# A change to a kernel

A Trainium2 kernel in raw Bass for eight cores. Each change is traced through the code before it is run; then its result is given, and at the end why.

## The inputs

From the reference program:

~~~python
kernel_name = 'mk_conv_seq_d2_conv_nchw64_r2_8c1685'
~~~

The reference program's inputs, by name, type and shape, before any split over the cores:

~~~text
x: float32 [32, 32, 32, 32]
L0_conv_pe_g: float32 [32]
L0_conv_pe_b: float32 [32]
L0_conv_norm1_g: float32 [2, 32]
L0_conv_norm1_b: float32 [2, 32]
L0_conv_qkv_w: float32 [2, 32, 96]
L0_conv_qkv_b: float32 [2, 96]
L0_conv_proj_w: float32 [2, 32, 32]
L0_conv_proj_b: float32 [2, 32]
L0_conv_rpb: float32 [2, 225, 8]
L0_conv_norm2_g: float32 [2, 32]
L0_conv_norm2_b: float32 [2, 32]
L0_conv_fc1_w: float32 [2, 32, 64]
L0_conv_fc1_b: float32 [2, 64]
L0_conv_fc2_w: float32 [2, 64, 32]
L0_conv_fc2_b: float32 [2, 32]
L1_conv_Wg: float32 [16, 32]
L1_conv_bg: float32 [16]
L1_conv_Wz: float32 [32, 16]
L1_conv_bz: float32 [32]
~~~

## The kernel

This version passes the check below. Parts that the changes do not touch are left out, as marked.

~~~python
import itertools
from contextlib import ExitStack
import numpy as np
import concourse.bass as bass
from concourse import mybir
F32 = mybir.dt.float32
F32R = mybir.dt.float32r
ACT = mybir.ActivationFunctionType
ALU = mybir.AluOpType
AX_X = mybir.AxisListType.X
P = 128
CORES = 8
C, SIDE = 32, 32
QUAD = P // C
IMGS = QUAD
TOK = SIDE * SIDE
WS, SHIFT, NH = 8, 4, 8
HD = C // NH
WTOK = WS * WS
SCALE = HD ** -0.5
HID = 2 * C
CI = C // 2
EPS = 1e-5
HALF = 512
HALVES = TOK // HALF
UNITS0 = (SIDE // WS) * (SIDE // (2 * WS))
GCOL = 32
def shape_constants():
# ... lines 29 to 31 left out
    same = (p[:, None] // C == p[None, :] // C).astype(f)
# ... lines 33 to 42 left out
    cols["onehot"] = np.tile(np.eye(WTOK, dtype=f), (2, 2))
    cols["img4"] = (p[:, None] // C == np.arange(QUAD)[None]).astype(f)
    cols["head8"] = ((p[:, None] % C) // HD == np.arange(NH)[None]).astype(f)
    x = p % 32
    cols["jsel"] = ((x < 16)[:, None] & (x[:, None] % 8 // HD == np.arange(2)[None])).astype(f)
# ... lines 48 to 51 left out
    cols["sel"] = sel
    cols["hsel"] = (p[:, None] % NH == np.arange(NH)[None]).astype(f)
    ind = np.zeros((P, 4, 2, WTOK), f)
    for r in range(64):
        ind[r, r % 32 // NH, r // 32] = 1
    cols["ind"] = ind.reshape(P, 4 * P)
    cols["ident"] = np.eye(P, dtype=f)
    cols["shift"] = (p[:, None] == (p - x + 16 + x % 16)[None]).astype(f)
# ... lines 60 to 63 left out
    for t, differ in enumerate((dx, dy, dx | dy)):
        mask[:, t] = np.tile(np.where(differ, f(-100), f(0)), (2, 1))
# ... lines 66 to 70 left out
    cols["den"] = np.tile(p[:, None] % 32 == CI, (1, C)).astype(f)
    return beside(cols)
def beside(cols):
    at, spans = 0, {}
    for name, a in cols.items():
        spans[name] = (at, at + a.shape[1])
        at += a.shape[1]
    return np.concatenate(list(cols.values()), 1), spans
def window_pairs():
    y, x = np.divmod(np.arange(WTOK), WS)
    return (y[:, None] - y[None] + WS - 1) * (2 * WS - 1) + x[:, None] - x[None] + WS - 1
def lay_out(w):
    f = np.float32
    def images(a):
        return np.tile(a.reshape(C, -1), (QUAD, 1))
    cols = {"pe_g": images(w["pe_g"]), "pe_b": images(w["pe_b"])}
    for b in range(2):
        for name, key, at in (("n1g", "norm1_g", 0), ("n1b", "norm1_b", 0), ("n2g", "norm2_g", 0), ("n2b", "norm2_b", 0),
                              ("qb", "qkv_b", 0), ("kb", "qkv_b", C), ("vb", "qkv_b", 2 * C), ("pb", "proj_b", 0),
                              ("f2b", "fc2_b", 0), ("f1b0_", "fc1_b", 0), ("f1b1_", "fc1_b", C)):
# ... lines 91 to 107 left out
    by_key = table[:, :, pairs.T].transpose(0, 2, 1, 3)
    biases = np.stack([by_query, by_key], 1).reshape(2, 2, WTOK, NH * WTOK)
    return *beside(cols), biases
def build(nc, x, consts, spans, weights, places, biases, out):
    ctx = ExitStack()
    with ctx:
        def sb(name, shape, dt=F32, where=ctx):
            return where.enter_context(nc.sbuf_tensor(name, shape, dt))
        def sem(name):
            return ctx.enter_context(nc.semaphore(name))
        ps = ctx.enter_context(nc.psum_tensor("ps", [P, 8, HALF], F32))
        xa = sb("xa", [P, TOK])
        xb = sb("xb", [P, TOK])
        cst = sb("cst", [P, consts.shape[1]])
        def const(name):
            return cst[:, spans[name][0]:spans[name][1]]
        ident, centre = const("ident"), const("centre")
        img4, head8 = const("img4"), const("head8")
        mask = const("mask").rearrange("p (t m) -> p t m", t=3)
        wts = sb("wts", [P, weights.shape[1]])
        def v(name):
            return wts[:, places[name][0]:places[name][1]]
        bm1 = sb("bm1", [P, 2, NH, WTOK])
        bq0 = sb("bq0", [P, NH * WTOK])
        bmq = sb("bmq", [P, 4, NH, WTOK], F32R)
        bmk = sb("bmk", [P, 3, NH, WTOK])
        sc1 = sb("sc1", [P, 2, 3 * C])
        sc2 = sb("sc2", [P, 2, HID])
        wq = sb("wq", [P, 2, QUAD, C])
        wk = sb("wk", [P, 2, QUAD, C])
        wv = sb("wv", [P, 2, 2, 2, C])
        wp = sb("wp", [P, 2, 2, C])
        w1 = sb("w1", [P, 2, 2, QUAD, C])
        w2 = sb("w2", [P, 2, 2, QUAD, C])
        folds = sb("folds", [P, 2, 6])
        def fold(blk, c):
            return folds[:, blk, c:c + 1]
        wg1 = sb("wg1", [P, GCOL])
        wghi = sb("wghi", [P, GCOL], F32R)
        wglo = sb("wglo", [P, GCOL], F32R)
        wgt = sb("wgt", [P, GCOL])
        wgu = sb("wgu", [P, GCOL])
        gw = sb("gw", [P, GCOL], F32R)
        gv = sb("gv", [P, 2, 8, GCOL])
        xq = sb("xq", [P, 2 * IMGS, P])
        hi4 = sb("hi4", [P, TOK], F32R)
        lo4 = sb("lo4", [P, TOK], F32R)
        lop = sb("lop", [P, QUAD, TOK], F32R)
        rop = sb("rop", [P, QUAD, TOK], F32R)
        m16 = sb("m16", [P, 2, 8, 2])
        m8 = sb("m8", [P, 2, 4])
        cr = sb("cr", [4, 2, P], F32R)
        ys = sb("ys", [P, 2, HALF])
        nd2 = sb("nd2", [P, 2, 2 * P])
        rcp = sb("rcp", [P, 2, P])
        tmp = sb("tmp", [P, 2, P])
        res = sb("res", [P, 2, P // SIDE, SIDE])
        sq = sb("sq", [P, HALVES, HALF])
        sd = sb("sd", [P, HALVES, P])
        rs = sb("rs", [P, HALVES, P])
        warm = sb("warm", [P, 16])
        ge = sb("ge", [P, 2, 2, HALF])
        qm = sb("qm", [P, 2, 4, 2, WTOK], F32R)
        kbx = sb("kbx", [P, 2, 4, NH, WTOK], F32R)
        kd = sb("kd", [P, 2, 4, 2, WTOK])
        qx = sb("qx", [P, 2, 4, NH, WTOK])
        ind = sb("ind", [64, 4, P], F32R)
        vx = sb("vx", [P, 2, 4, NH, 32])
        hn = sb("hn", [P, TOK])
        hs = sb("hs", [P, 2, P])
        q32 = sb("q32", [P, 2, 2, WTOK])
        k32 = sb("k32", [P, 2, 2, WTOK])
        mxx = sb("mxx", [64, 2, NH, WTOK], F32R)
        mneg = sb("mneg", [P, 2, 32])
        ex = sb("ex", [P, 2, 4, HALF])
        e3 = ex[:].rearrange("p b t n -> p (b t) n")
        nd = sb("nd", [P, 2, 4, WTOK])
        rden = sb("rden", [P, 2, 4, WTOK])
        ots = sb("ots", [P, 2, 4, WTOK])
        s_const = sem("s_const")
        s_x = [sem(f"s_x{h}") for h in range(HALVES)]
        s_wts, s_rest, s_bm, s_biask, s_biasq = (
            sem("s_wts"), sem("s_rest"), sem("s_bm"), [sem(f"s_biask{b}") for b in range(2)],
            [sem(f"s_biasq{b}") for b in range(2)])
        p_set, p_mask, s_onehot, s_ind, s_gw, s_bq0, s_bk0 = [sem(n) for n in (
            "p_set", "p_mask", "s_onehot", "s_ind", "s_gw", "s_bq0", "s_bk0")]
        s_foldmm, s_fold, s_set = sem("s_foldmm"), sem("s_fold"), sem("s_set")
        s_wset = sem("s_wset")
        (s_cen, s_kept, s_sq, s_var, s_sd, s_rstd, s_bc, s_norm, s_aff, s_f1, s_gelu, s_f2, s_mres) = [
            [sem(f"s_{n}{h}") for h in range(HALVES)]
            for n in "cen kept sq var sd rstd bc norm aff f1 gelu f2 mres".split()]
        (a_hs, a_qk, a_v, a_q32, a_k32, a_qm, a_kb, a_kd, a_qx, a_vx, a_mx, a_red, a_mt, a_mxx, a_s, a_exp,
         a_pv, a_nd, a_den, a_rden, a_ots, a_pr, a_res, a_kbd) = [sem("a_" + n) for n in (
             "hs qk v q32 k32 qm kb kd qx vx mx red mt mxx s exp pv nd den rden ots pr res kbd".split())]
        (n_hi, n_lo, n_mx, n_red, n_m8, n_mt, n_cr, n_g, n_gv, n_s, n_exp, n_pv, n_y, n_z, n_nd, n_rcp, n_tmp,
         n_res, n_zero) = [sem("n_" + n) for n in (
             "hi lo mx red m8 mt cr g gv s exp pv y z nd rcp tmp res zero".split())]
        n_ops = [sem(f"n_ops{i}") for i in range(QUAD)]
        n_c = [sem(f"n_c{u}") for u in range(HALVES * IMGS)]
        n_first = [sem(f"n_first{n}") for n in range(2)]
        n_xq = [sem(f"n_xq{u}") for u in range(HALVES * IMGS)]
        n_out = [sem(f"n_out{n}") for n in range(2)]
        def after(eng, signal, count):
            if count > 0:
                eng.wait_ge(signal, count)
        def units(n, body):
            for i in range(n):
                body(i // 2, i % 2, lambda off: 0 <= i + off < n)
        varsel = const("varsel")
        spread = const("spread").rearrange("p (t n) -> p t n", t=QUAD)
        def half_cols(t, h):
            return t[:, h * HALF:(h + 1) * HALF]
        def turned(h):
            first = h * HALF + SHIFT * SIDE
            count = min(HALF, TOK - first)
            return [(first, count, 0)] + [(0, HALF - count, count)] * (count < HALF)
        def token_half(n, h):
            return turned(h) if n == 4 else [(h * HALF, HALF, 0)]
        def norm_banks(n, h):
            if h == 0 and n in (2, 4):
                return 1, 1, 1
            if (n, h) == (3, 1):
                return 6, 1, 1
            return 2 * h, 2 * h + 1, 4 + h
        def pcen(n, h):
            return ps[:, norm_banks(n, h)[0], :]
        def pvar(n, h):
            return ps[:, norm_banks(n, h)[1], 0:P]
        def pbc(n, h):
            return ps[:, norm_banks(n, h)[2], :]
        def centred(pe, n, h, src):
            for first, count, to in token_half(n, h):
                mm = nc.tensor.matmul(pcen(n, h)[:, to:to + count], centre, src[:, first:first + count], start=True, stop=True)
            mm.then_inc(s_cen[h], 1)
        def variances(pe, n, h):
            pe.wait_ge(s_sq[h], n + 1)
            for t in range(QUAD):
                mm = nc.tensor.matmul(pvar(n, h)[C * t:C * t + C], varsel, sq[:, h, t * P:(t + 1) * P],
                                      start=True, stop=True)
            mm.then_inc(s_var[h], 1)
        def factors(pe, n, h):
            pe.wait_ge(s_rstd[h], n + 1)
            for t in range(QUAD):
                mm = nc.tensor.matmul(pbc(n, h)[:, t * P:(t + 1) * P], spread[:, t], rs[:, h], start=True, stop=True)
            mm.then_inc(s_bc[h], 1)
        def keep_clock(bank, n):
            for _ in range(n):
                nc.tensor.matmul(ps[:, bank, 0:P], centre, centre, start=True, stop=True)
        def squares(act, n, h):
            act.wait_ge(s_cen[h], n + 1)
            nc.scalar.activation(sq[:, h], pcen(n, h), ACT.Square).then_inc(s_sq[h], 1)
        def deviations(act, n, h):
            act.wait_ge(s_var[h], n + 1)
            nc.scalar.activation(sd[:, h], pvar(n, h), ACT.Sqrt, bias=const("eps")).then_inc(s_sd[h], 1)
        def kept(act, n, h, dst):
            act.wait_ge(s_cen[h], n + 1)
            nc.scalar.activation(half_cols(dst, h), pcen(n, h), ACT.Copy).then_inc(s_kept[h], 1)
        def invert(dve, n, h):
            dve.wait_ge(s_sd[h], n + 1)
            nc.vector.reciprocal(rs[:, h], sd[:, h]).then_inc(s_rstd[h], 1)
        def normalised(dve, n, h, dst):
            dve.wait_ge(s_bc[h], n + 1)
            dve.wait_ge(s_kept[h], n + 1)
            nc.vector.tensor_tensor(half_cols(dst, h), half_cols(dst, h), pbc(n, h), ALU.mult).then_inc(s_norm[h], 1)
        def embedded(dve, h):
            dve.wait_ge(s_norm[h], 1)
            nc.vector.tensor_scalar(half_cols(xa, h), half_cols(xa, h), v("pe_g"), v("pe_b"),
                                    ALU.mult, ALU.add).then_inc(s_aff[h], 1)
        loads = itertools.count()
        def table(func):
            n = next(loads)
            nc.scalar.activation(warm[:, n:n + 1], const("eps"), func)
        def expand(pe, blk, h):
            pe.wait_ge(s_norm[h], 2 * blk + 3)
            for f in range(2):
                nc.tensor.matmul(ps[:, 2 * h + f, :], w1[:, blk, f].rearrange("p a b -> p (a b)"),
                                 half_cols(hn, h), start=True, stop=True).then_inc(s_f1[h], 1)
        def gelu(act, blk, h, f):
            act.wait_ge(s_f1[h], 2 * blk + f + 1)
            nc.scalar.activation(ge[:, h, f, :], ps[:, 2 * h + f, :], ACT.Gelu,
                                 bias=fold(blk, 4 + f)).then_inc(s_gelu[h], 1)
        def contract(pe, blk, h):
            pe.wait_ge(s_gelu[h], 2 * blk + 2)
            for f in range(2):
                mm = nc.tensor.matmul(ps[:, 4 + h, :], w2[:, blk, f].rearrange("p a b -> p (a b)"), ge[:, h, f, :],
                                      start=(f == 0), stop=(f == 1))
            mm.then_inc(s_f2[h], 1)
# ... lines 295 to 308 left out
        def strip(blk, it):
            if blk == 0:
                return [(0, WS, WS * it)]
            if it < SIDE // WS - 1:
                return [(0, WS, WS * it + SHIFT)]
            return [(0, SHIFT, SIDE - SHIFT), (SHIFT, SHIFT, 0)]
# ... lines 315 to 317 left out
        po = ps[:, 6, 0:256]
        pmt = ps[0:64, 7, 0:64]
        pdn = ps[:, 7, 64:320]
        ppr = ps[:, 7, 320:448].rearrange("p (w n) -> p w n", w=2)
        def bias_loads(u):
            return 16 * ((2, 2) if u < UNITS0 else (4, 6) if u < 2 * UNITS0 - 2 else (6, 10))[u % 2]
        def bias_query_loads(u):
            return 16 * ((0, 0) if u < UNITS0 else (2, 4) if u < 2 * UNITS0 - 2 else (4, 8))[u % 2]
        def pairs(tile, b, a):
            return tile[:, b].rearrange("p (w a) x n -> p w a x n", a=2)[:, :, a]
        def half_of(blk, u):
            return (u % UNITS0 // 2) // 2 if blk == 0 else min(u % UNITS0 // 2, 1)
        def att_tensor(pe, u0, n, mlp, ahead, src):
            blk = u0 // n
            def values(u, b, queries):
                pe.wait_ge(a_hs, u + 1)
                pe.wait_ge(a_q32, queries)
                after(pe, a_vx, u)
                for w in range(2):
                    for j in range(2):
                        mm = nc.tensor.matmul(ps[64 * j:64 * j + 64, 0, P + 64 * w:P + 64 * w + 64],
                                              hs[:, b, 64 * w:64 * w + 64], wv[:, u // UNITS0, j].rearrange("p a c -> p (a c)"),
                                              start=True, stop=True)
                mm.then_inc(a_v, 1)
            def queries_keys(u, b):
                pe.wait_ge(a_hs, u + 1)
                after(pe, a_q32, u)
                after(pe, a_k32, u)
                after(pe, a_vx, u - 1)
                nc.tensor.matmul(ps[:, 0, 0:P], wq[:, u // UNITS0].rearrange("p i c -> p (i c)"), hs[:, b, :], start=True, stop=True)
                nc.tensor.matmul(ps[:, 1, 0:P], wk[:, u // UNITS0].rearrange("p i c -> p (i c)"), hs[:, b, :],
                                 start=True, stop=True).then_inc(a_qk, 1)
            def max_scores(u, b, t):
                if t == 0:
                    pe.wait_ge(a_qm, u + 1)
                    pe.wait_ge(a_kb, u + 1)
                    after(pe, s_biask[b], bias_query_loads(u))
                after(pe, a_red, 4 * u + t - 1)
                nc.tensor.matmul(ps[:, 2 + t % 2, :], qm[:, b, t].rearrange("p j n -> p (j n)"),
                                 kbx[:, b, t].rearrange("p h m -> p (h m)"), start=True, stop=True).then_inc(a_mx, 1)
            def max_rows(u, b):
                pe.wait_ge(a_red, 4 * u + 4)
                after(pe, a_res, u - 2)
                after(pe, a_rden, u - 1)
                for j in range(2):
                    mm = nc.tensor.matmul(ps[32 * j:32 * j + 32, 7, 0:64], mneg[:, b, :],
                                          ident[:, 64 * j:64 * j + 64], start=True, stop=True)
                mm.then_inc(a_mt, 1)
            def exp_scores(u, b, t):
# ... lines 367 to 374 left out
                if t == 0:
                    pe.wait_ge(a_mxx, u + 1)
                nc.tensor.matmul(o, ind[:, t], mxx[:, b].rearrange("p h n -> p (h n)"),
                                 start=False, stop=True).then_inc(a_s, 1)
            def sums(u, b):
# ... lines 380 to 389 left out
            def denominators(u, b):
                pe.wait_ge(a_nd, u + 1)
                after(pe, a_res, u)
                nc.tensor.matmul(pdn, const("shift"), nd[:, b].rearrange("p t n -> p (t n)"),
                                 start=True, stop=True).then_inc(a_den, 1)
            def project(u, b, later):
                pe.wait_ge(a_ots, u + 1)
                if later:
                    pe.wait_ge(a_mxx, u + 3)
                for a in range(2):
                    mm = nc.tensor.matmul(ppr[64 * a:64 * a + 64], wp[:, u // UNITS0].rearrange("p j c -> p (j c)"),
                                          ots[:, b].rearrange("p (w a) n -> p w a n", a=2)[:, :, a], start=True, stop=True)
                mm.then_inc(a_pr, 1)
# ... lines 403 to 473 left out
        def att_scalar(act, u0, n, mlp, ahead):
            blk = u0 // n
            def queries(u, b):
                act.wait_ge(a_qk, u + 1)
                after(act, a_qm, u - 1)
                after(act, a_qx, u - 1)
                nc.scalar.activation(q32[:, b], pq, ACT.Identity, bias=fold(u // UNITS0, 0)).then_inc(a_q32, 1)
            def max_queries(u, b):
                act.wait_ge(a_q32, u + 1)
                after(act, a_mx, 4 * u - 4)
                for a in range(2):
                    for j in range(2):
                        r = slice(64 * a + C * j, 64 * a + C * j + C)
                        op = nc.scalar.activation(pairs(qm, b, a)[r, :, j], q32[r, b], ACT.Copy)
                op.then_inc(a_qm, 1)
            def exp_keys(u, b):
                act.wait_ge(a_k32, u + 1)
                after(act, a_s, 4 * u - 4)
                for a in range(2):
                    for j in range(2):
                        r = slice(64 * a + C * j, 64 * a + C * j + C)
                        op = nc.scalar.activation(pairs(kd, b, a)[r, :, j], k32[r, b], ACT.Copy)
                op.then_inc(a_kd, 1)
            def exps(u, b, t):
                after(act, a_pv, u - 1)
                act.wait_ge(a_s, 4 * u + t + 1)
                nc.scalar.activation(ex[:, b, t, :], ps[:, 4 + t % 2, :], ACT.Exp).then_inc(a_exp, 1)
            def values(u, b):
                act.wait_ge(a_v, u + 1)
                after(act, a_pv, u - 1)
                for j in range(2):
                    r = slice(64 * j, 64 * j + 64)
                    for e in range(2):
                        at = 8 * e + HD * j
                        op = nc.scalar.activation(
                            vx[r, b].rearrange("p t (g e) c -> p t g e c", e=2)[:, :, :, e, at:at + HD],
                            pvv[r, :, :, e], ACT.Copy)
                op.then_inc(a_vx, 1)
            def sums_copy(u, b):
                act.wait_ge(a_pv, u + 1)
                after(act, a_ots, u - 1)
                nc.scalar.activation(nd[:, b].rearrange("p t n -> p (t n)"), po, ACT.Copy).then_inc(a_nd, 1)
            queries(u0, 0)
            values(u0, 0)
# ... lines 518 to 532 left out
                if inside(2) and not early:
                    max_queries(u + 2, k)
                exps(u, k, 1)
                if early:
                    queries(u + 2, k)
                    max_queries(u + 2, k)
                if u == u0 + n - 2:
                    table(ACT.Sqrt)
                    deviations(act, mlp, 0)
                if inside(-1):
                    sums_copy(u - 1, 1 - k)
                if inside(1):
                    values(u + 1, 1 - k)
                if u == u0 + n - 2:
                    table(ACT.Exp)
                exps(u, k, 2)
                exps(u, k, 3)
                if u == u0 + n - 3:
                    squares(act, mlp, 0)
                    kept(act, mlp, 0, hn)
            units(n, unit)
            table(ACT.Gelu)
            sums_copy(u0 + n - 1, 1)
            for f in range(2):
                gelu(act, blk, 0, f)
            table(ACT.Sqrt)
        def att_vector(dve, u0, n, tokens, mlp, ahead):
            rows = tokens[:].rearrange("p (y x) -> p y x", x=SIDE)
            blk = u0 // n
            def keys(u, b):
                dve.wait_ge(a_qk, u + 1)
                after(dve, a_kd, u - 1)
                after(dve, a_kb, u - 1)
                nc.vector.tensor_scalar(k32[:, b], pk, fold(u // UNITS0, 1), None, ALU.add).then_inc(a_k32, 1)
            def spread(u, b, a):
                if a == 0:
                    dve.wait_ge(a_q32, u + 1)
                    after(dve, a_s, 4 * u - 4)
                r = slice(64 * a, 64 * a + 64)
                op = nc.vector.tensor_tensor(
                    pairs(qx, b, a)[r], q32[r, b].unsqueeze(2).broadcast_to([64, 2, NH, WTOK]),
                    head8[r].unsqueeze(1).unsqueeze(3).broadcast_to([64, 2, NH, WTOK]), ALU.mult)
                if a == 1:
                    op.then_inc(a_qx, 1)
            def first_keys(u):
                dve.wait_ge(a_k32, u + 1)
                after(dve, a_mx, 4 * u)
                r = slice(64, P)
                nc.vector.tensor_tensor(
                    pairs(kbx, 0, 1)[r], k32[r, 0].unsqueeze(2).broadcast_to([64, 2, NH, WTOK]),
                    head8[r].unsqueeze(1).unsqueeze(3).broadcast_to([64, 2, NH, WTOK]), ALU.mult).then_inc(a_kbd, 1)
            def maxima(u, b, t):
                if t == 0:
                    after(dve, a_mt, u - 1)
                dve.wait_ge(a_mx, 4 * u + t + 1)
                nc.vector.tensor_reduce(mneg[:, b, NH * t:NH * t + NH],
                                        ps[:, 2 + t % 2, :].rearrange("p (h m) -> p h m", h=NH), AX_X, ALU.max,
                                        negate=True).then_inc(a_red, 1)
            def max_spread(u, b):
                dve.wait_ge(a_mt, u + 1)
                after(dve, a_s, 4 * u - 4)
                nc.vector.tensor_tensor(mxx[:, b], pmt.unsqueeze(1).broadcast_to([64, NH, WTOK]),
                                        const("hsel")[0:64].unsqueeze(2).broadcast_to([64, NH, WTOK]),
                                        ALU.mult).then_inc(a_mxx, 1)
            def reciprocals(u, b):
                dve.wait_ge(a_den, u + 1)
                after(dve, a_ots, u - 1)
                nc.vector.reciprocal(rden[:, b].rearrange("p t n -> p (t n)"), pdn).then_inc(a_rden, 1)
            def residual(u, b, it):
                dve.wait_ge(a_pr, u + 1)
                for w in range(2):
                    window = ppr[:, w, :].rearrange("p (r s) -> p r s", s=WS)
                    for r, count, y in strip(blk, it):
                        at = rows[:, y:y + count, 16 * b + 8 * w:16 * b + 8 * w + 8]
                        op = nc.vector.scalar_tensor_tensor(at, window[:, r:r + count], fold(blk, 3), at,
                                                            ALU.add, ALU.add)
                op.then_inc(a_res, 1)
            keys(u0, 0)
            ahead(0)
            first_keys(u0)
            spread(u0, 0, 0)
            keys(u0 + 1, 1)
            for t in range(4):
                maxima(u0, 0, t)
                if t == 1:
                    ahead(1)
            spread(u0, 0, 1)
            def unit(i, k, inside):
                u = u0 + 2 * i + k
                first, early = not inside(-1), not inside(-2)
                if inside(2) and not early:
                    keys(u + 2, k)
                max_spread(u, k)
                if first:
                    ahead(2)
                if not inside(1):
                    invert(dve, mlp, 0)
                if inside(1):
                    maxima(u + 1, 1 - k, 0)
                if first:
                    ahead(3)
                if inside(1):
                    maxima(u + 1, 1 - k, 1)
                if inside(1):
                    spread(u + 1, 1 - k, 0)
                if early:
                    keys(u + 2, k)
                if inside(-2):
                    residual(u - 2, k, i - 1)
                if inside(1):
                    spread(u + 1, 1 - k, 1)
                    maxima(u + 1, 1 - k, 2)
                    maxima(u + 1, 1 - k, 3)
                if not inside(1):
                    normalised(dve, mlp, 0, hn)
                if inside(-1):
                    reciprocals(u - 1, 1 - k)
            units(n, unit)
            residual(u0 + n - 2, 0, n // 2 - 1)
            reciprocals(u0 + n - 1, 1)
            dve.wait_ge(a_rden, u0 + n)
            dve.wait_ge(a_nd, u0 + n)
            dve.wait_ge(a_ots, u0 + n - 1)
# ... lines 656 to 658 left out
        def att_pool(pool, u0, n, normed, norm, between):
            rows = normed[:].rearrange("p (y x) -> p y x", x=SIDE)
            blk = u0 // n
            def stage(u, b, it):
                pool.wait_ge(s_norm[half_of(blk, u)], norm + 1)
                after(pool, a_qk, u - 1)
                after(pool, a_v, u - 1)
                for w in range(2):
                    window = hs[:, b, 64 * w:64 * w + 64].rearrange("p (r s) -> p r s", s=WS)
                    for r, count, y in strip(blk, it):
                        op = nc.gpsimd.tensor_copy(window[:, r:r + count],
                                                   rows[:, y:y + count, 16 * b + 8 * w:16 * b + 8 * w + 8])
                op.then_inc(a_hs, 1)
            def spread(u, b, staged):
# ... lines 673 to 676 left out
                for a in range(1 if u == u0 else 2):
                    r = slice(64 * a, 64 * a + 64)
                    op = nc.gpsimd.tensor_tensor(
                        pairs(kbx, b, a)[r], k32[r, b].unsqueeze(2).broadcast_to([64, 2, NH, WTOK]),
                        head8[r].unsqueeze(1).unsqueeze(3).broadcast_to([64, 2, NH, WTOK]), ALU.mult)
                op.then_inc(a_kb, 1)
            def normalise(u, b, spreads):
                pool.wait_ge(a_kb, spreads)
                pool.wait_ge(a_rden, u + 1)
                pool.wait_ge(a_nd, u + 1)
                nc.gpsimd.tensor_tensor(ots[:, b], nd[:, b], rden[:, b], ALU.mult).then_inc(a_ots, 1)
            stage(u0, 0, 0)
            stage(u0 + 1, 1, 0)
# ... lines 690 to 701 left out
                    spread(u + 2, k, u + 3)
                if inside(3):
                    pool.wait_ge(a_kb, u + 3)
                    stage(u + 3, 1 - k, i + 1 + k)
                between(u - u0)
            units(n, unit)
            normalise(u0 + n - 2, 0, u0 + n)
        set_steps, pool_steps = [0], [0]
        def settle(dve, op):
            set_steps[0] += 1
            op.then_inc(s_set, 1)
            dve.wait_ge(s_set, set_steps[0])
        def pool_settle(pool, op):
            pool_steps[0] += 1
            op.then_inc(p_set, 1)
            pool.wait_ge(p_set, pool_steps[0])
        def pfold(blk):
            return ps[:, 6 + blk, 0:64]
        def fold_product(blk, to, w, vector):
            for i in range(QUAD):
                mm = nc.tensor.matmul(pfold(blk)[C * i:C * i + C, to:to + 1], w, vector, start=True, stop=True)
            return mm
        def fold_tensor(blk):
            nc.tensor.matmul(pfold(blk)[:, 16:16 + C], const("sel")[0:C, :], v(f"rp{blk}")[0:C, :], start=True, stop=True)
            for c in range(3):
                fold_product(blk, c, v(f"rq{blk}")[0:C, c * C:(c + 1) * C], v(f"n1b{blk}")[0:C])
            for f in range(2):
                mm = fold_product(blk, 4 + f, v(f"r1{blk}")[0:C, f * C:(f + 1) * C], v(f"n2b{blk}")[0:C])
            mm.then_inc(s_foldmm, 1)
        def fold_values(pe, blk):
            pe.wait_ge(s_fold, blk + 1)
            fold_product(blk, 8, v(f"rp{blk}")[0:C, :], folds[0:C, blk, 2:3]).then_inc(s_foldmm, 1)
        def fold_vector(dve, blk):
            dve.wait_ge(s_foldmm, blk + 1)
            for j in range(2):
                nc.vector.tensor_scalar(wp[:, blk, j, :], pfold(blk)[:, 16:16 + C], const("jsel")[:, j:j + 1], None, ALU.mult)
            nc.vector.tensor_scalar(fold(blk, 0), pfold(blk)[:, 0:1], v(f"qb{blk}"), SCALE, ALU.add, ALU.mult)
            for c, name in ((1, "kb"), (2, "vb"), (4, "f1b0_"), (5, "f1b1_")):
                op = nc.vector.tensor_scalar(fold(blk, c), pfold(blk)[:, c:c + 1], v(f"{name}{blk}"), None, ALU.add)
            op.then_inc(s_fold, 1)
        def fold_last(dve, blk):
            dve.wait_ge(s_foldmm, blk + 3)
            nc.vector.tensor_scalar(fold(blk, 3), pfold(blk)[:, 8:9], v(f"pb{blk}"), None, ALU.add).then_inc(s_fold, 1)
        def weights_pool(pool, blk):
            nc.gpsimd.tensor_scalar(sc1[:, blk, 0:C], v(f"rq{blk}")[:, 0:C], v(f"n1g{blk}"), SCALE, ALU.mult, ALU.mult)
            nc.gpsimd.tensor_scalar(sc1[:, blk, C:3 * C], v(f"rq{blk}")[:, C:3 * C], v(f"n1g{blk}"), 0.0, ALU.mult, ALU.add)
            pool_settle(pool, nc.gpsimd.tensor_scalar(sc2[:, blk], v(f"r1{blk}"), v(f"n2g{blk}"), 0.0, ALU.mult, ALU.add))
            own = img4.unsqueeze(2).broadcast_to([P, QUAD, C])
            nc.gpsimd.tensor_tensor(wq[:, blk], sc1[:, blk, 0:C].unsqueeze(1).broadcast_to([P, QUAD, C]), own, ALU.mult)
            nc.gpsimd.tensor_tensor(wk[:, blk], sc1[:, blk, C:2 * C].unsqueeze(1).broadcast_to([P, QUAD, C]), own, ALU.mult)
            for j in range(2):
                nc.gpsimd.tensor_tensor(
                    wv[:, blk, j], sc1[:, blk, 2 * C:3 * C].unsqueeze(1).broadcast_to([P, 2, C]),
                    img4.rearrange("p (a j) -> p j a", j=2)[:, j].unsqueeze(2).broadcast_to([P, 2, C]), ALU.mult)
            for f in range(2):
                nc.gpsimd.tensor_tensor(w1[:, blk, f], sc2[:, blk, f * C:f * C + C].unsqueeze(1).broadcast_to([P, QUAD, C]),
                                        own, ALU.mult)
                op = nc.gpsimd.tensor_tensor(
                    w2[:, blk, f], v(f"r2{blk}")[:, f * C:f * C + C].unsqueeze(1).broadcast_to([P, QUAD, C]), own, ALU.mult)
            op.then_inc(s_wset, 1)
        def attention_zeros(pool):
            pool_settle(pool, nc.gpsimd.memset(vx[:].rearrange("p b t h e -> p (b t h e)"), 0.0))
            for j in range(2):
                for e in range(2):
                    at = 16 + 8 * e + HD * j
                    op = nc.gpsimd.memset(vx[64 * j:64 * j + 64].rearrange("p b t (g e) c -> p (b t) g e c", e=2)
                                          [:, :, :, e, at:at + HD], 1.0)
            return op
        def attention_onehots(dve):
            for t in (qm, kd):
                op = nc.vector.memset(t[:].rearrange("p b t x n -> p (b t x n)").bitcast(F32), 0.0)
            settle(dve, op)
            dve.wait_ge(s_const, CONST_LOADED)
            for a in range(2):
                other = slice(64 - 64 * a, 128 - 64 * a)
                one = const("onehot")[other].unsqueeze(1).broadcast_to([64, 4, 2 * WTOK])
                for t in (qm, kd):
                    op = nc.vector.tensor_copy(
                        t[other].rearrange("p b (w a) x n -> p (b w) a (x n)", a=2)[:, :, a], one)
            op.then_inc(s_onehot, 1)
        def bias_masked(kind, table):
            to = (bmq if table == 0 else bmk)[:, kind]
            if kind == 3:
                return nc.gpsimd.tensor_copy(to, bm1[:, table])
            return nc.gpsimd.tensor_tensor(
                to, bm1[:, table], mask[:, kind].unsqueeze(1).broadcast_to([P, NH, WTOK]), ALU.add)
        def bias_by_query(act):
            act.wait_ge(s_bq0, 32)
            for a in range(2):
                other = slice(64 - 64 * a, 128 - 64 * a)
                op = nc.scalar.activation(
                    kbx[other].rearrange("p b (w a) h m -> p (b w) a (h m)", a=2)[:, :, a],
                    bq0[other].unsqueeze(1).broadcast_to([64, 4, NH * WTOK]), ACT.Copy)
            op.then_inc(s_bk0, 1)
        def bias_rows(sp, tile, signal, table, b, ws, rows):
            for a in range(2):
                other = slice(64 - 64 * a, 128 - 64 * a)
                to = tile[other].rearrange("p b (w a) h m -> p b a w (h m)", a=2)[:, b, a, ws]
                biases_of = rows(other, table).unsqueeze(1).broadcast_to([64, ws.stop - ws.start, NH * WTOK])
                if tile is kbx:
                    to, biases_of = to.bitcast(F32), biases_of.bitcast(F32)
                sp.dma_start(to, biases_of).then_inc(signal[b], 16)
        def value_weights(pool):
            pool_settle(pool, nc.gpsimd.tensor_tensor(wg1[:], v("wg"), const("gone"), ALU.add))
            pool_settle(pool, nc.gpsimd.tensor_copy(wghi[:], wg1[:]))
            pool_settle(pool, nc.gpsimd.tensor_tensor(wglo[:], wg1[:], wghi[:].bitcast(F32), ALU.subtract))
            gp = const("gpart")
            nc.gpsimd.tensor_scalar(wgt[:], wghi[:].bitcast(F32), gp[:, 0:1], 0.0, ALU.mult, ALU.add)
            pool_settle(pool, nc.gpsimd.tensor_scalar(wgu[:], wglo[:].bitcast(F32), gp[:, 1:2], 0.0, ALU.mult, ALU.add))
            nc.gpsimd.tensor_tensor(gw[:], wgt[:], wgu[:], ALU.add).then_inc(s_gw, 1)
        def split(dve, h):
            dve.wait_ge(s_mres[h], 2)
            for first, count, to in turned(h):
                at = h * HALF + to
                op = nc.vector.tensor_copy(hi4[:, at:at + count], xb[:, first:first + count])
            op.then_inc(n_hi, 1)
            dve.wait_ge(n_hi, h + 1)
            for first, count, to in turned(h):
                at = h * HALF + to
                op = nc.vector.tensor_tensor(lo4[:, at:at + count], xb[:, first:first + count],
                                             hi4[:, at:at + count].bitcast(F32), ALU.subtract)
            op.then_inc(n_lo, 1)
        BLOCKS = TOK // P
        PARTS = HALVES * IMGS
        LEAD = 16
        SCORES = BLOCKS * PARTS
        QUEUED = BLOCKS // 2
        ROWS_AT, VALUES_AT = 10, 12
        SUMS_LAG, COPY_AT, FINISH_AT = 3, 11, 16
        STEPS = SCORES + LEAD + FINISH_AT + 4
        py = ps[:, 6, :]
# ... lines 833 to 835 left out
        AHEAD = QUEUED
        def block_and_half(m):
            s = m % (2 * BLOCKS)
            return (s % QUEUED, s // QUEUED) if m < BLOCKS else (s // 2, s % 2)
        def one_of(step, every, count):
            i, rest = divmod(step, every)
            return i if rest == 0 and 0 <= i < count else None
        def scores(out, lhs, rhs, i, nb, h):
            return nc.tensor.matmul(out, lhs[:, i, nb * P:(nb + 1) * P], rhs[:, i, h * HALF:(h + 1) * HALF],
                                    start=True, stop=True)
        def first_operands(copy, h, which, signal):
            at = slice(h * HALF, (h + 1) * HALF)
            for dst, n, part in which:
                op = copy(dst[C * n:C * n + C, 0, at], part[0:C, at].bitcast(F32))
            op.then_inc(signal, 1)
        def nl_tensor(pe):
            def max_scores(m):
                i, s = divmod(m, 2 * BLOCKS)
                if s == 0:
                    pe.wait_ge(n_ops[i], OPERANDS)
                if m in (AHEAD, BLOCKS):
                    for signal in n_first:
                        pe.wait_ge(signal, 1 + m // BLOCKS)
                after(pe, n_red, m - 2)
                scores(ps[:, m % 3, :], lop[0:P - 1], rop[0:P - 1], i, *block_and_half(m)).then_inc(n_mx, 1)
            def max_scores_ahead(m):
                if m == 2:
                    pe.wait_ge(s_gelu[1], 4)
                max_scores(m)
            def max_rows(u):
                pe.wait_ge(n_m8, u + 1)
                after(pe, n_cr, u)
                after(pe, n_gv, (u + 1) // 2)
                after(pe, n_nd, u - 2)
                nc.tensor.transpose(pm, m8[:, u % 2, :], ident).then_inc(n_mt, 1)
            def values(i):
                pe.wait_ge(n_cr, 2 * i + 1)
                for m in range(BLOCKS):
                    mm = nc.tensor.matmul(pg[:, m, :], lop[:, i, m * P:(m + 1) * P], gw[:], start=True, stop=True)
                mm.then_inc(n_g, 1)
            def exp_scores(e):
                u, nb = divmod(e, BLOCKS)
                if nb == 0:
                    pe.wait_ge(n_c[u], 16)
                after(pe, n_exp, e - 2)
                scores(ps[:, 3 + e % 3, :], lop, rop, u // 2, nb, u % 2).then_inc(n_s, 1)
            def sums(u, q):
                pe.wait_ge(n_exp, BLOCKS * u + QUEUED * (q + 1))
                if q == 0:
                    pe.wait_ge(n_gv, u // 2 + 1)
                    after(pe, n_y, u)
                for s in range(QUEUED):
                    nb = QUEUED * q + s
                    mm = nc.tensor.matmul(py[C * s:C * s + C, :], gv[:, u // 2 % 2, nb, :], e3[:, nb, :],
                                          start=(q == 0), stop=(q == 1))
                mm.then_inc(n_pv, 1)
            def finish(u):
# ... lines 893 to 896 left out
                after(pe, n_nd, u)
                for o, w in ((pnum, v("wz")), (pden, const("den"))):
                    for q in range(QUAD):
                        mm = nc.tensor.matmul(o[C * q:C * q + C, :], w, ys[:, u % 2, q * P:(q + 1) * P],
# ... lines 901 to 920 left out
        def add_tokens(engine, u):
            t = tmp[:, u % 2, :].rearrange("p (y x) -> p y x", x=SIDE)
            own = xq[:, u, :].rearrange("p (y x) -> p y x", x=SIDE)
            for x0, x1 in ((0, SIDE - SHIFT), (SIDE - SHIFT, SIDE)):
                tx = (x0 + SHIFT) % SIDE
                op = engine.tensor_tensor(res[:, u % 2, :, tx:tx + x1 - x0], t[:, :, x0:x1], own[:, :, x0:x1], ALU.add)
            return op
# ... lines 928 to 941 left out
            def invert_sums(u, part):
                at = part * P // 2
                if part == 0:
                    dve.wait_ge(n_nd, u + 1)
                    after(dve, n_tmp, u - 1)
                nc.vector.reciprocal(rcp[:, u % 2, at:at + P // 2], nd2[:, u % 2, P + at:P + at + P // 2])\
                    .then_inc(n_rcp, 1)
# ... lines 949 to 972 left out
        def nl_scalar(act):
            def shift_rows(u):
                act.wait_ge(n_mt, u + 1)
                nc.scalar.activation(cr[:, u % 2, :], pm, ACT.Copy).then_inc(n_cr, 1)
            def copy_values(i):
                act.wait_ge(n_g, i + 1)
                after(act, n_pv, 4 * (i - 1))
                nc.scalar.activation(gv[:, i % 2], pg, ACT.Copy).then_inc(n_gv, 1)
            def copy_sums(u):
                act.wait_ge(n_pv, 2 * u + 2)
                after(act, n_z, u - 1)
                nc.scalar.activation(ys[:, u % 2, :], py, ACT.Copy).then_inc(n_y, 1)
            def copy_result(u):
                act.wait_ge(n_z, u + 1)
                after(act, n_tmp, u - 1)
                nc.scalar.activation(nd2[:, u % 2, :], ps[:, 7, 0:2 * P], ACT.Copy).then_inc(n_nd, 1)
            act.wait_ge(n_hi, 2)
            for part in ((rop, 0, hi4), (rop, 1, hi4)), ((lop, 0, hi4),):
                first_operands(lambda out, at: nc.scalar.activation(out, at, ACT.Copy), 1, part, n_first[1])
            for step in range(STEPS):
                e = step - LEAD
# ... lines 994 to 1005 left out
        def nl_pool(pool):
            def finish(u):
                pool.wait_ge(n_rcp, 2 * u + 2)
                after(pool, n_res, u - 1)
                nc.gpsimd.tensor_tensor(tmp[:, u % 2, :], nd2[:, u % 2, 0:P], rcp[:, u % 2, :], ALU.mult).then_inc(n_tmp, 1)
                pool.wait_ge(n_tmp, u + 1)
                pool.wait_ge(n_xq[u], 16 * QUAD)
                after(pool, n_out[u % 2], 16 * QUAD * (u // 2))
                add_tokens(nc.gpsimd, u).then_inc(n_res, 1)
            for u in range(PARTS - 1):
                finish(u)
        OPERANDS = 6 * 16
        ROWS = P // SIDE
        def image_rows(u, q):
            return ((u % 2) * HALF // SIDE + ROWS * q + SHIFT) % SIDE
        def nl_sync(sp):
            def operands(i, at=slice(0, TOK)):
                r = slice(C * i, C * i + C)
                for dst, parts in ((lop, (hi4, lo4, hi4)), (rop, (hi4, hi4, lo4))):
                    for n, part in enumerate(parts):
                        sp.dma_start(dst[C * n:C * n + C, i, at].bitcast(F32), part[r, at].bitcast(F32)).then_inc(n_ops[i], 16)
            def shift_row(u):
                sp.wait_ge(n_cr, u + 1)
                h = u % 2
                sp.dma_start(rop[P - 1:P, u // 2, h * HALF:(h + 1) * HALF].bitcast(F32), cr[:, u % 2, :].bitcast(F32))\
                    .then_inc(n_c[u], 16)
            def beside(u):
                i = u // 2
                for q in range(QUAD):
                    y = image_rows(u, q)
                    sp.dma_start(xq[C * q:C * q + C, u, :], xb[C * i:C * i + C, y * SIDE:y * SIDE + P]).then_inc(n_xq[u], 16)
            def store(u):
                sp.wait_ge(n_res, u + 1)
                for q in range(QUAD):
                    y = image_rows(u, q)
                    sp.dma_start(out[u // 2, :, y:y + ROWS, :], res[C * q:C * q + C, u % 2]).then_inc(n_out[u % 2], 16)
# ... lines 1042 to 1060 left out
        TOTAL = 2 * UNITS0
        FIRST_CONSTS = spans["img4"][0]
        CONST_LOADED = 16
        FOLDED = 4
        @block.sync
        def _(sp):
# ... lines 1067 to 1074 left out
            def masked(kind):
                def rows(other, n):
                    table = bmq[other, kind] if n == 0 else bm1[other, 1] if kind == PLAIN else bmk[other, kind]
                    return table.rearrange("p h m -> p (h m)")
                return rows
            RIGHT, BELOW, BOTH, PLAIN = range(4)
# ... lines 1081 to 1096 left out
            for n in range(2):
                sp.wait_ge(n_out[n], 16 * QUAD * PARTS // 2)
        @block.gpsimd
        def _(pool):
            pool_settle(pool, attention_zeros(pool))
            pool.wait_ge(s_const, CONST_LOADED)
            pool.wait_ge(s_wts, 16)
            pool.wait_ge(s_rest, 16)
            weights_pool(pool, 0)
            weights_pool(pool, 1)
            def between(u):
                if u == 0:
                    pool.wait_ge(s_bm, 32)
                pool.wait_ge(a_kb, min(u + 3, UNITS0))
                if u < 6:
                    bias_masked(u // 2, u % 2).then_inc(p_mask, 1)
                    pool.wait_ge(p_mask, u + 1)
                if u == 6:
                    bias_masked(3, 0).then_inc(p_mask, 1)
                    pool.wait_ge(p_mask, u + 1)
            att_pool(pool, 0, UNITS0, xb, 1, between)
            pool.wait_ge(a_ots, UNITS0)
            value_weights(pool)
            pool.wait_ge(s_gw, 1)
            def rows_beside(u):
                tile, i = ((lop, 1.0), (rop, 0.0))[u % 2], u // 2
                if i < IMGS:
                    pool.wait_ge(a_kb, min(UNITS0 + u + 3, 2 * UNITS0))
                    pool.wait_ge(a_hs, min(UNITS0 + u + 4, 2 * UNITS0))
                    pool.wait_ge(a_ots, UNITS0 + max(u - 1, 0))
                    nc.gpsimd.memset(tile[0][3 * C:P, i].bitcast(F32), tile[1]).then_inc(n_zero, 1)
                    pool.wait_ge(n_zero, u + 1)
            att_pool(pool, UNITS0, UNITS0, xa, 3, rows_beside)
            nl_pool(pool)
        @block.tensor
        def _(pe):
            pe.wait_ge(s_const, CONST_LOADED)
            keep_clock(5, 4)
            for h in range(HALVES):
                pe.wait_ge(s_x[h], 16)
                centred(pe, 0, h, xa)
            for h in range(HALVES):
                variances(pe, 0, h)
            keep_clock(5, 3)
            for h in range(HALVES):
                factors(pe, 0, h)
            pe.wait_ge(s_rest, 16)
            pe.wait_ge(s_wts, 16)
            fold_tensor(0)
            for h in range(HALVES):
                pe.wait_ge(s_aff[h], 1)
                centred(pe, 1, h, xa)
            fold_tensor(1)
            for h in range(HALVES):
                variances(pe, 1, h)
            keep_clock(5, 3)
            for blk in range(2):
                fold_values(pe, blk)
            for h in range(HALVES):
                factors(pe, 1, h)
            pe.wait_ge(s_wset, 1)
            pe.wait_ge(s_fold, FOLDED)
            pe.wait_ge(s_onehot, 1)
            pe.wait_ge(s_ind, 1)
            pe.wait_ge(s_bk0, 1)
            att_tensor(pe, 0, UNITS0, 2, lambda step: None, xa)
            pe.wait_ge(s_mres[0], 1)
            centred(pe, 3, 0, xb)
            pe.wait_ge(a_res, UNITS0)
            centred(pe, 2, 1, xa)
            variances(pe, 3, 0)
            variances(pe, 2, 1)
            keep_clock(7, 4)
            factors(pe, 3, 0)
            keep_clock(7, 6)
            pe.wait_ge(s_wset, 2)
            def second_half(step):
                if step == 0:
                    factors(pe, 2, 1)
                    keep_clock(7, 4)
                    expand(pe, 0, 1)
                elif step == 1:
                    contract(pe, 0, 1)
                elif step == 2:
                    pe.wait_ge(s_mres[1], 1)
                    centred(pe, 3, 1, xb)
                elif step == 3:
                    pe.wait_ge(a_k32, UNITS0 + 2)
                    variances(pe, 3, 1)
                else:
                    factors(pe, 3, 1)
            att_tensor(pe, UNITS0, UNITS0, 4, second_half, xb)
            pe.wait_ge(a_res, 2 * UNITS0)
            centred(pe, 4, 1, xb)
            variances(pe, 4, 1)
            keep_clock(7, 5)
            factors(pe, 4, 1)
            keep_clock(7, 3)
            expand(pe, 1, 1)
            pe.wait_ge(n_zero, 2 * IMGS)
            pe.wait_ge(s_gw, 1)
            max_scores_ahead, rest = nl_tensor(pe)
            for m in range(AHEAD - 1):
                max_scores_ahead(m)
            contract(pe, 1, 1)
            max_scores_ahead(AHEAD - 1)
            keep_clock(7, 10)
            rest()
        @block.scalar
        def _(act):
            x_q = x.rearrange("i c h w -> (i c) (h w)")
            for h in range(HALVES):
                act.dma_start(half_cols(xa, h), x_q[:, h * HALF:(h + 1) * HALF]).then_inc(s_x[h], 16)
            for r in range(2):
                act.dma_start(bq0[64 * r:64 * r + 64], biases[0, 0]).then_inc(s_bq0, 16)
            act.wait_ge(s_const, CONST_LOADED)
            table(ACT.Sqrt)
            for n in range(2):
                for h in range(HALVES):
                    squares(act, n, h)
                for h in range(HALVES):
                    deviations(act, n, h)
                for h in range(HALVES):
                    kept(act, n, h, (xa, xb)[n])
                if n == 0:
                    bias_by_query(act)
            table(ACT.Exp)
            act.wait_ge(s_rest, 16)
            nc.scalar.activation(ind[:], const("ind")[0:64].rearrange("p (t n) -> p t n", t=4), ACT.Copy).then_inc(s_ind, 1)
            act.wait_ge(s_fold, FOLDED)
            act.wait_ge(s_wset, 1)
            act.wait_ge(s_onehot, 1)
            att_scalar(act, 0, UNITS0, 2, lambda step: None)
            squares(act, 3, 0)
            squares(act, 2, 1)
            deviations(act, 3, 0)
            kept(act, 3, 0, xa)
            deviations(act, 2, 1)
            kept(act, 2, 1, hn)
            table(ACT.Gelu)
            def second_half(step):
                if step == 0:
                    for f in range(2):
                        gelu(act, 0, 1, f)
                    table(ACT.Sqrt)
                elif step == 1:
                    squares(act, 3, 1)
                else:
                    deviations(act, 3, 1)
                    kept(act, 3, 1, xa)
                    table(ACT.Exp)
            att_scalar(act, UNITS0, UNITS0, 4, second_half)
            squares(act, 4, 1)
            deviations(act, 4, 1)
            kept(act, 4, 1, hn)
            table(ACT.Gelu)
            for f in range(2):
                gelu(act, 1, 1, f)
            table(ACT.Exp)
            for h in range(HALVES):
                act.wait_ge(s_mres[h], 2)
            nl_scalar(act)
        @block.vector
        def _(dve):
            attention_onehots(dve)
            for h in range(HALVES):
                invert(dve, 0, h)
            dve.wait_ge(s_wts, 16)
            for h in range(HALVES):
                normalised(dve, 0, h, xa)
                embedded(dve, h)
            dve.wait_ge(s_rest, 16)
            for blk in range(2):
                fold_vector(dve, blk)
            for h in range(HALVES):
                invert(dve, 1, h)
            for blk in range(2):
                fold_last(dve, blk)
            for h in range(HALVES):
                normalised(dve, 1, h, xb)
            att_vector(dve, 0, UNITS0, xa, 2, lambda step: None)
            invert(dve, 3, 0)
            normalised(dve, 3, 0, xa)
            invert(dve, 2, 1)
            def second_half(step):
                if step == 0:
                    normalised(dve, 2, 1, hn)
                elif step == 1:
                    mlp_residual(dve, 0, 1)
                elif step == 2:
                    invert(dve, 3, 1)
                else:
                    normalised(dve, 3, 1, xa)
# ... lines 1290 to 1298 left out
def kernel(**inputs):
# ... lines 1300 to 1304 left out
    def give(name, a):
        a = np.ascontiguousarray(a)
        repeated[name] = a
        return nc.dram_tensor(name, a.shape, mybir.dt.from_np(a.dtype), kind="ExternalInput").ap()
    images = np.ascontiguousarray(inputs["x"]).reshape(CORES, IMGS, C, SIDE, SIDE)
    x = nc.dram_tensor("x_dram", [IMGS, C, SIDE, SIDE], F32, kind="ExternalInput").ap()
# ... lines 1311 to 1315 left out
    out = nc.dram_tensor("out_dram", [IMGS, C, SIDE, SIDE], F32, kind="ExternalOutput").ap()
# ... lines 1317 to 1321 left out
~~~

## The check

Each version is built for the chip and then run in the instruction-level simulator with its race detector on. The run must end, and the outputs must be finite and agree with the reference within bounds. A version can fail by a data race, a semaphore race, a deadlock, NaN or inf, wrong values, a read of memory that it has not written, or a refusal by the build. The simulator fills memory that was never written with NaN and refuses most reads of bytes that still belong to an earlier tile.

## Change 1, to the kernel above

~~~diff
--- before.py
+++ after.py
@@ -171,13 +171,13 @@
         kbx = sb("kbx", [P, 2, 4, NH, WTOK], F32R)
         kd = sb("kd", [P, 2, 4, 2, WTOK])
         qx = sb("qx", [P, 2, 4, NH, WTOK])
-        ind = sb("ind", [64, 4, P], F32R)
+        ind = sb("ind", [P, 4, P], F32R)
         vx = sb("vx", [P, 2, 4, NH, 32])
         hn = sb("hn", [P, TOK])
         hs = sb("hs", [P, 2, P])
         q32 = sb("q32", [P, 2, 2, WTOK])
         k32 = sb("k32", [P, 2, 2, WTOK])
-        mxx = sb("mxx", [64, 2, NH, WTOK], F32R)
+        mxx = sb("mxx", [P, 2, NH, WTOK], F32R)
         mneg = sb("mneg", [P, 2, 32])
         ex = sb("ex", [P, 2, 4, HALF])
         e3 = ex[:].rearrange("p b t n -> p (b t) n")
@@ -189,6 +189,7 @@
         s_wts, s_rest, s_bm, s_biask, s_biasq = (
             sem("s_wts"), sem("s_rest"), sem("s_bm"), [sem(f"s_biask{b}") for b in range(2)],
             [sem(f"s_biasq{b}") for b in range(2)])
+        s_blank = sem("s_blank")
         p_set, p_mask, s_onehot, s_ind, s_gw, s_bq0, s_bk0 = [sem(n) for n in (
             "p_set", "p_mask", "s_onehot", "s_ind", "s_gw", "s_bq0", "s_bk0")]
         s_foldmm, s_fold, s_set = sem("s_foldmm"), sem("s_fold"), sem("s_set")
@@ -591,7 +592,7 @@
             def max_spread(u, b):
                 dve.wait_ge(a_mt, u + 1)
                 after(dve, a_s, 4 * u - 4)
-                nc.vector.tensor_tensor(mxx[:, b], pmt.unsqueeze(1).broadcast_to([64, NH, WTOK]),
+                nc.vector.tensor_tensor(mxx[0:64, b], pmt.unsqueeze(1).broadcast_to([64, NH, WTOK]),
                                         const("hsel")[0:64].unsqueeze(2).broadcast_to([64, NH, WTOK]),
                                         ALU.mult).then_inc(a_mxx, 1)
             def reciprocals(u, b):
@@ -760,6 +761,8 @@
                     w2[:, blk, f], v(f"r2{blk}")[:, f * C:f * C + C].unsqueeze(1).broadcast_to([P, QUAD, C]), own, ALU.mult)
             op.then_inc(s_wset, 1)
         def attention_zeros(pool):
+            nc.gpsimd.memset(mxx[64:P].rearrange("p b h n -> p (b h n)").bitcast(F32), 0.0).then_inc(s_blank, 1)
+            pool.wait_ge(s_blank, 1)
             pool_settle(pool, nc.gpsimd.memset(vx[:].rearrange("p b t h e -> p (b t h e)"), 0.0))
             for j in range(2):
                 for e in range(2):
@@ -1158,6 +1161,7 @@
             pe.wait_ge(s_fold, FOLDED)
             pe.wait_ge(s_onehot, 1)
             pe.wait_ge(s_ind, 1)
+            pe.wait_ge(s_blank, 1)
             pe.wait_ge(s_bk0, 1)
             att_tensor(pe, 0, UNITS0, 2, lambda step: None, xa)
             pe.wait_ge(s_mres[0], 1)
@@ -1222,7 +1226,7 @@
                     bias_by_query(act)
             table(ACT.Exp)
             act.wait_ge(s_rest, 16)
-            nc.scalar.activation(ind[:], const("ind")[0:64].rearrange("p (t n) -> p t n", t=4), ACT.Copy).then_inc(s_ind, 1)
+            nc.scalar.activation(ind[:], const("ind").rearrange("p (t n) -> p t n", t=4), ACT.Copy).then_inc(s_ind, 1)
             act.wait_ge(s_fold, FOLDED)
             act.wait_ge(s_wset, 1)
             act.wait_ge(s_onehot, 1)
~~~

### Trace

1. The hunks, in order.
 - `ind` goes from `[64, 4, P]` to `[P, 4, P]`, and `mxx` from `[64, 2, NH, WTOK]` to `[P, 2, NH, WTOK]`, both F32R.
 - Semaphore `s_blank` is new.
 - `max_spread` writes `mxx[0:64, b]`.
 - `attention_zeros` gains a Pool memset of `mxx[64:P]` and a wait on `s_blank`.
 - PE waits for `s_blank` >= 1 before the first `att_tensor`.
 - ScalarE fills `ind[:]` from all 128 rows of `const("ind")`.

2. Space. `ind` takes 4·128·4 = 2048 bytes per partition, and `mxx` takes 2·8·64·4 = 4096. Only the partition count changes. A tensor on fewer partitions already reserves its bytes on all 128, so growth is 0 bytes.

3. Semaphore count. The printed ones are 1+2+3+2+2 = 10, then 7, 3 and 1 give 21. The per-half list adds 26 (47), `a_` adds 24 (71), `n_` adds 19 (90), and the lists 4+8+2+8+2 add 24 (114). `s_blank` makes 115, far below the 256 that the Trainium skill gives in its overview.

4. The reader is `nc.tensor.matmul(o, ind[:, t], mxx[:, b].rearrange("p h n -> p (h n)"), start=False, stop=True)`. It had K=64 and now has K=128. `ind[:, t]` is [128, 128] and `mxx[:, b]` is [128, 512]; the output is still 128 by 512 fp32, one bank. The `start=False` flag is unchanged, so the sum adds onto the scores group opened before it. The lines defining `o` and that group are left out; their output footprint does not depend on K.

5. Who supplies rows 64 to 127 of `ind`? The host builds `ind = np.zeros((P, 4, 2, WTOK), f)` and the loop `for r in range(64)` sets ones only below row 64. The reshape `(P, 4 * P)` is 4·2·64 = 512 columns, so `const("ind")` is [128, 512] and splits as t=4, n=128, matching `ind[:]`. The upper rows are zero.

6. Are those rows of `cst` loaded when ScalarE reads them? The DMA lines are left out. `act.wait_ge(s_rest, 16)` precedes the copy. One increment of 16 covers the part from `img4` on, and `img4` precedes `ind` in `cols`. Full-height constants after it, such as `jsel` and `ident`, are used on 128 partitions after the same semaphore. The printed code shows a full-height load of this part.

7. Who supplies rows 64 to 127 of `mxx`? The memset covers `mxx[64:P]` flattened to 2·8·64 = 1024 columns, so both b=0 and b=1. `max_spread` writes rows 0 to 63 of the slot b, [64, 8, 64], the same shape as both inputs. Unit 0 reads rows 0–63 from DVE and 64–127 zeros; unit 1 reads slot 1 the same way; unit 15, b=1, still meets the single memset, since no printed line writes those rows later. The upper products are 0·0, finite, so the sum does not change.

8. Is the memset legal? It runs on GpSimd, on SBUF, 64 partitions from 64, through `.bitcast(F32)`. Feeding zeros so written to an F32R matmul is also what `lop[3 * C:P, i].bitcast(F32)` does with 1.0, and zero needs no rounding to be exact.

9. Order. Could PE read before the zeros land? The memset carries `.then_inc(s_blank, 1)` and PE does `pe.wait_ge(s_blank, 1)` before `att_tensor(pe, 0, ...)`; every later read is on PE after it. The increment is on the producing instruction, so it means completion. The `ind` copy increments `s_ind`, awaited likewise.

10. Could the memset race DVE's first `max_spread`? The partitions are disjoint, 64–127 against 0–63. Rewrites of slot b by DVE are held by `after(dve, a_s, 4 * u - 4)`: for u=2 this is 4, unit 0's last exp score; for u=15 it is 56, unit 13's.

11. Could the new semaphore be met by different increments or stall? It has one increment and two waits of 1, with no clear. The memset is Pool's first instruction and waits for nothing, so neither the Pool wait nor the PE wait can close a cycle. `pool_settle` counts stay aligned, since the memset uses its own semaphore.

12. VectorE operands of `max_spread`: one PSUM input `pmt` and one SBUF input `hsel`, start partition 0, and the output still starts at 0. No pair of SBUF inputs arises.

13. Weighing. No fault was found in space, shapes, values or order. The riskiest new access is PE's read of `mxx[64:P]`; the memset plus `pe.wait_ge(s_blank, 1)` closes it. The widened constant read rests on `s_rest`. The forecast is a pass.

Verdict before the run: it passes the check (chance of passing: 95 in 100).

### Result

The version passed the check. It also gave the right result on a Trainium2 chip.

## Why change 1 passed

A near version failed with a data race:

~~~text
RaceCondition: Serialization hazard (Pool instruction with Q7 core 0 writing SBUF partitions 64-79 then Pool instruction with Q7 core 4 writing SBUF partitions 64-79): the earlier instruction is Pool instruction #5 and engine Pool is only synchronized with Pool instructions through #4 when the current instruction issues; two Q7 cores both reading, or both writing, the same 16 SBUF partitions at the same time can corrupt data and hang the Pool engine (seen on trn2 hardware). Make the Pool engine wait for the earlier instruction's completion before it issues the current one.
Earlier instruction:
[cut]
~~~

From that version to this one:

~~~diff
--- before.py
+++ after.py
@@ -763,4 +763,5 @@
         def attention_zeros(pool):
             nc.gpsimd.memset(mxx[64:P].rearrange("p b h n -> p (b h n)").bitcast(F32), 0.0).then_inc(s_blank, 1)
+            pool.wait_ge(s_blank, 1)
             pool_settle(pool, nc.gpsimd.memset(vx[:].rearrange("p b t h e -> p (b t h e)"), 0.0))
             for j in range(2):
~~~

The version could most easily have broken on the Pool engine. The new memset `mxx[64:P]` starts at partition 64, so Q7 core 0 serves partitions 64-79. The next instruction, the memset of all of `vx`, starts at partition 0, so core 4 serves those partitions. The buffers differ, but two cores would write the same 16 SBUF partitions.

The rule comes from the message: two Q7 cores both reading, or both writing, the same 16 partitions at once can corrupt data and hang the Pool engine. The Trainium skill's GPSIMD page adds that consecutive Pool instructions are not a barrier between cores.

The line that keeps it right is `pool.wait_ge(s_blank, 1)` in `attention_zeros`, which waits for the first memset's own completion increment. The near version differs only by lacking it. Its message names core 0 then core 4, both writing 64-79, which matches the two memsets.

The later `vx` memsets from partition 64 also move to core 0, but `pool_settle` around the full `vx` memset orders them after core 4's writes.

The values hold too: rows 64 to 127 of `mxx` are zero, and rows 64 to 127 of `ind` are zero because `for r in range(64)` sets ones only below 64. PE waits for `s_blank` and `s_ind` before `att_tensor`.

The trace in hindsight. The forecast was right. Steps 5, 7 and 9 decided the values and the order towards PE, and they hold.

The trace missed the main risk. Step 11 asked only whether the new semaphore could be met by different increments or stall, and step 13 ranked PE's read of `mxx[64:P]` as riskiest. No step compared the start partitions of the two neighbouring Pool memsets, so the wait's real purpose went unexplained.

The recount agrees: 115 semaphores, 1024 memset columns per partition, and thresholds 4 and 56. One sentence of the trace is false: step 6 ends by saying that the printed code shows a full-height load, but the DMA lines are left out, as the same step says. The 128-partition uses of `jsel` and `ident` after `s_rest` only imply such a load.

Steps 4 and 6 rested on left-out lines: the opening of the score group and the load of `cst`. The pass in the simulator and the right result on the chip settle both doubts for this version.

To carry over. When a change adds a Pool instruction starting at a nonzero partition, compare its start partition with those of its Pool neighbours. If different Q7 cores write the same 16 partitions, even in different buffers, a completion wait or an explicit drain must stand between them.
